# A change to a kernel

A Trainium2 kernel in raw Bass. Each change is traced through the code before it is run; then its result is given, and at the end why.

## The inputs

From the reference program:

~~~python
kernel_name = 'mk_sandwich_d1_jaxref_r8_cc53a6'
~~~

The reference program's inputs, by name, type and shape:

~~~text
L0_attn_x: float32 [1, 1024, 256]
L0_attn_w_norm: float32 [256]
L0_attn_W_in: float32 [1552, 256]
L0_attn_w_conv: float32 [512, 1, 4]
L0_attn_dt_bias: float32 [16]
L0_attn_A_log: float32 [16]
L0_attn_W_h2i: float32 [512, 16]
L0_attn_W_out: float32 [256, 512]
L0_ffn_gate_w: float32 [64, 256]
L0_ffn_e_bias: float32 [64]
L0_ffn_w1: float32 [64, 128, 256]
L0_ffn_w2: float32 [64, 256, 128]
L0_ffn_shared_up_w: float32 [512, 256]
L0_ffn_shared_down_w: float32 [256, 512]
~~~

## The kernel

This version passes the check below. Parts that the changes do not touch are left out, as marked.

~~~python
from contextlib import ExitStack
import numpy as np
import concourse.bass as bass
from concourse import mybir
P = 128
T, D = 1024, 256
NT = T // P
KD = D // P
DI, H, N, TAPS = 512, 16, 16, 4
CI = DI // P
HN = H * N
R = HN // P
HT = T // 2
HI = NT // 2
GT = 2
NGR = NT // GT
E, CAP, TOPK, NG, TOPG = 64, 64, 6, 8, 4
GE = E // NG
EI = 128
SHW = 512
SC = SHW // P
PAIRS = E // 2
# ... lines 23 to 32 stand in the diff
ACT = mybir.ActivationFunctionType
AX_X = mybir.AxisListType.X
XI0, DT0, B0, C0, Z0 = 0, CI, CI + R, CI + 2 * R, CI + 3 * R
NPROJ = Z0 + CI
C_ID = 0
C_SEL = C_ID + P
# ... lines 39 to 48 stand in the diff
    c[:, C_ID:C_ID + P] = np.eye(P)
    for q in range(2):
        col = np.arange(P)
        hit = (col[None, :] // 64 == q) & (p[:, None] // 32 == (col[None, :] % 64) // N)
        c[:, C_SEL + q * P:C_SEL + (q + 1) * P] = hit / 32.0
    c[:, C_TRI:C_TRI + P] = p[:, None] < p[None, :]
# ... lines 55 to 72 stand in the diff
        def sem(name):
            return ctx.enter_context(nc.semaphore(name))
        cst = sb("cst", [P, NCONST])
        ident = cst[:, C_ID:C_ID + P]
        ones_b = sb("ones_b", [P, P], BF16)
        tri_b = sb("tri_b", [P, P], BF16)
        x_sb = sb("x_sb", [P, NT, D])
        xl_sb = sb("xl_sb", [P, NT, D])
        xn_sb = sb("xn_sb", [P, NT, D])
        xT_sb = sb("xT_sb", [P, KD, T])
        xi_sb = sb("xi_sb", [P, CI, TAPS - 1 + T])
        cv_sb = sb("cv_sb", [P, CI, T])
        sz_sb = sb("sz_sb", [P, CI, T])
        b_sb = sb("b_sb", [P, R, T])
        c_sb = sb("c_sb", [P, R, T])
        sp_sb = sb("sp_sb", [P, R, T])
        dt_sb = sb("dt_sb", [P, R, T])
        da_sb = sb("da_sb", [P, R, T])
        win_sb = sb("win_sb", [P, KD, NPROJ * P])
        wh_sb = sb("wh_sb", [P, R, DI])
        wo_sb = sb("wo_sb", [P, CI, D])
        gw_sb = sb("gw_sb", [P, KD, E])
        eb_sb = sb("eb_sb", [P, E])
        su_sb = sb("su_sb", [P, KD, SHW])
        sd_sb = sb("sd_sb", [P, SC, D])
# ... lines 98 to 103 left out
        ring = sb("ring", [P, RING, 2, 2 * D])
        st = sb("st", [P, NT, 6])
        mv = sb("mv", [P, NT, 2])
        var = sb("var", [P, NT])
        rstd = sb("rstd", [P, NT])
        nmr = sb("nmr", [P, NT])
        msq = sb("msq", [P, NT])
        rms = sb("rms", [P, NT])
        std = sb("std", [P, NT])
# ... lines 113 to 132 stand in the diff
        gmask = dt_flat[:, 1408:1440]
        cmp_a = da_flat[:, 0:256]
        cmp_b = da_flat[:, 512:768]
        picked = da_flat[:, 1024:1536].rearrange("p (i e) -> p i e", e=E)
        keyt = da_flat[:, 1536:2048].rearrange("p (i h e) -> p i h e", i=HI, h=2)
# ... lines 138 to 167 stand in the diff
        ch_loaded = sem("ch_loaded")
        wh_loaded = sem("wh_loaded")
# ... lines 170 to 174 left out
        ring_loaded = [sem(f"ring_loaded{s}") for s in range(RING)]
# ... lines 176 to 181 left out
        ln_ready = sem("ln_ready")
# ... lines 183 to 185 left out
        proj_done = sem("proj_done")
# ... lines 187 to 204 left out
        xf_ready = sem("xf_ready")
        x1_ready = sem("x1_ready")
        xf_stored = sem("xf_stored")
# ... lines 208 to 214 left out
        keyt_ready = sem("keyt_ready")
        keys_in_psum = sem("keys_in_psum")
# ... lines 217 to 228 stand in the diff
        gT_ready = sem("gT_ready")
        up_done = sem("up_done")
# ... lines 231 to 249 stand in the diff
            sp.dma_start(ring[:, s, :, :].rearrange("p b n -> p (b n)"), w_exp[j, :, :]).then_inc(ring_loaded[s], 16)
        @block.sync
        def _(sp):
            for g in range(NGR):
                sp.dma_start(x_sb[:, GT * g:GT * (g + 1), :], x_v[:, GT * g:GT * (g + 1), :]).then_inc(x_loaded[g], 16)
                if g == 1:
                    sp.dma_start(cst[:], consts).then_inc(cst_loaded, 16)
            sp.dma_start(ch_sb[:], chan).then_inc(ch_loaded, 16)
            sp.dma_start(win_sb[:], w_in.rearrange("(k p) n -> p k n", p=P)).then_inc(win_loaded, 16)
            sp.dma_start(wh_sb[:], w_h2i.rearrange("(r p) n -> p r n", p=P)).then_inc(wh_loaded, 16)
            sp.dma_start(wo_sb[:], w_out.rearrange("(c p) n -> p c n", p=P)).then_inc(wo_loaded, 16)
            sp.dma_start(gw_sb[:], gate_w.rearrange("(k p) n -> p k n", p=P)).then_inc(gw_loaded, 16)
            sp.dma_start(eb_sb[:], e_bias).then_inc(eb_loaded, 16)
            sp.dma_start(su_sb[:], w_su.rearrange("(k p) n -> p k n", p=P)).then_inc(su_loaded, 16)
# ... lines 264 to 325 stand in the diff
            links = [0]
            def link(ins):
                links[0] += 1
                ins.then_inc(act_link, 1)
                act.wait_ge(act_link, links[0])
            roots = [0]
            act.wait_ge(warm_zeroed, 1)
            def root(src, g):
                roots[0] += 1
                act.wait_ge(var_ready, roots[0])
                a.activation(std[:, GT * g:GT * (g + 1)], src[:, GT * g:GT * (g + 1)], ACT.Sqrt).then_inc(std_ready, 1)
# ... lines 337 to 347 stand in the diff
            act.wait_ge(ch_loaded, 16)
            for h in range(2):
# ... lines 350 to 352 left out
                for k in range(KD):
                    act.wait_ge(xT_in_psum, KD * h + k + 1)
                    a.activation(xT_sb[:, k, HT * h:HT * (h + 1)], bank[KD * h + k][:], ACT.Copy,
                                 scale=w_norm[:, k:k + 1]).then_inc(xT_ready, 1)
            def softplus_and_decay(h):
                s = slice(HT * h, HT * (h + 1))
                for r in range(R):
                    act.wait_ge(dt_read, R * h + r + 1)
                    a.activation(sp_sb[:, r, s], bank[4 + (NPROJ * h + DT0 + r) % 4][:], ACT.Abs,
                                 bias=dt_bias[:, r:r + 1]).then_inc(abs_ready, 1)
                for r in range(R):
                    act.wait_ge(abs_ready, R * h + r + 1)
                    link(a.activation(sp_sb[:, r, s], sp_sb[:, r, s], ACT.Exp, scale=-1.0))
                for r in range(R):
                    a.activation(sp_sb[:, r, s], sp_sb[:, r, s], ACT.Ln, bias=1.0).then_inc(sp_ready, 1)
            def decay(h):
                s = slice(HT * h, HT * (h + 1))
                for r in range(R):
                    act.wait_ge(dt_ready, R * h + r + 1)
                    a.activation(da_sb[:, r, s], dt_sb[:, r, s], ACT.Exp, scale=neg_a[:, r:r + 1]).then_inc(da_ready, 1)
            def leave(h, m, dst, ready, func=ACT.Copy):
                n = NPROJ * h + m
                act.wait_ge(proj_done, n + 1)
                a.activation(dst, bank[4 + n % 4][:], func).then_inc(ready, 1)
            for h in range(2):
                s = slice(HT * h, HT * (h + 1))
# ... lines 379 to 386 left out
                for c in range(CI):
                    act.wait_ge(conv_ready, CI * h + c + 1)
                    a.activation(cv_sb[:, c, s], cv_sb[:, c, s], ACT.Silu).then_inc(xs_ready, 1)
                for c in range(CI):
                    leave(h, Z0 + c, sz_sb[:, c, s], z_ready, ACT.Silu)
            for h in range(2):
# ... lines 393 to 405 stand in the diff
                    a.activation(xT_sb[:, k, HT * h:HT * (h + 1)], bank[4 + k][:], ACT.Copy).then_inc(xfT_ready, 1)
                act.wait_ge(logits_done, h + 1)
                a.activation(score[:, HI * h:HI * (h + 1), :], bank[6][:, 0:HI * E].rearrange("p (i e) -> p i e", e=E),
                             ACT.Sigmoid).then_inc(score_ready, 1)
            for n in range(2 * SC):
                m, h = n % SC, n // SC
                act.wait_ge(up_s_done, n + 1)
                dst = hs_sb[:, m, HT * h:HT * (h + 1)]
# ... lines 414 to 437 stand in the diff
            links = [0]
            def link(ins):
                links[0] += 1
                ins.then_inc(dve_link, 1)
                dve.wait_ge(dve_link, links[0])
# ... lines 443 to 449 stand in the diff
                link(ins)
                s = slice(GT * g, GT * (g + 1))
                v.tensor_scalar(var[:, s], mv[:, s, 1], LN_EPS, None, ALU.add).then_inc(var_ready, 1)
            roots = [0]
            def shift(g):
                s = slice(GT * g, GT * (g + 1))
                roots[0] += 1
                dve.wait_ge(std_ready, roots[0])
                link(v.reciprocal(rstd[:, s], std[:, s]))
                v.scalar_tensor_tensor(out=nmr[:, s], in0=mv[:, s, 0], scalar=-1.0, in1=rstd[:, s],
                                       op0=ALU.mult, op1=ALU.mult).then_inc(nmr_ready, 1)
            def mean_square(g):
                s = slice(GT * g, GT * (g + 1))
                for i in range(GT * g, GT * (g + 1)):
                    dve.wait_ge(ln_ready, i + 1)
                    ins = v.scalar_tensor_tensor(out=xn_sb[:, i, :], in0=xl_sb[:, i, :], scalar=1.0 / D,
                                                 in1=xl_sb[:, i, :], op0=ALU.mult, op1=ALU.mult,
                                                 accum_out=msq[:, i:i + 1])
                link(ins)
                v.tensor_scalar(msq[:, s], msq[:, s], RMS_EPS, None, ALU.add).then_inc(var_ready, 1)
            def rms_norm(g):
                s = slice(GT * g, GT * (g + 1))
                roots[0] += 1
                dve.wait_ge(std_ready, roots[0])
                link(v.reciprocal(rms[:, s], std[:, s]))
                for i in range(GT * g, GT * (g + 1)):
# ... lines 476 to 489 stand in the diff
                s = slice(HT * h, HT * (h + 1))
                dve.wait_ge(xi_ready, CI * h + c + 1)
                link(v.tensor_scalar(cv_sb[:, c, s], xi_sb[:, c, HT * h:HT * h + HT], taps[:, c, 0:1], None, ALU.mult))
                for k in range(1, TAPS):
                    ins = v.scalar_tensor_tensor(out=cv_sb[:, c, s], in0=xi_sb[:, c, HT * h + k:HT * h + k + HT],
                                                 scalar=taps[:, c, k:k + 1], in1=cv_sb[:, c, s],
                                                 op0=ALU.mult, op1=ALU.add)
# ... lines 497 to 500 left out
            def step_size(h, r):
                s = slice(HT * h, HT * (h + 1))
                n = NPROJ * h + DT0 + r
                dve.wait_ge(proj_done, n + 1)
                src = bank[4 + n % 4][:]
                v.tensor_scalar(dt_sb[:, r, s], src, dt_bias[:, r:r + 1], 0.0, ALU.add, ALU.max)\
                    .then_inc(dt_read, 1)
            def scan(h, r):
                s = slice(HT * h, HT * (h + 1))
                dve.wait_ge(mean_done, R * h + r + 1)
                v.tensor_tensor(dt_sb[:, r, s], bank[R * h + r][:], dt_sb[:, r, s], ALU.mult).then_inc(mean_read, 1)
                dve.wait_ge(mean_read, R * h + r + 1)
                dve.wait_ge(b_ready, R * h + r + 1)
                link(v.tensor_tensor(b_sb[:, r, s], dt_sb[:, r, s], b_sb[:, r, s], ALU.mult))
# ... lines 515 to 518 left out
                v.tensor_tensor(c_sb[:, r, s], sp_sb[:, r, s], c_sb[:, r, s], ALU.mult).then_inc(hc_ready, 1)
            def take_steps(h):
# ... lines 521 to 526 left out
                for r in range(R):
                    dve.wait_ge(sp_ready, R * h + r + 1)
                    dve.wait_ge(dt_read, R * h + r + 1)
                    v.tensor_tensor(dt_sb[:, r, s], dt_sb[:, r, s], sp_sb[:, r, s], ALU.add).then_inc(dt_ready, 1)
# ... lines 531 to 538 left out
            def gate(h):
                s = slice(HT * h, HT * (h + 1))
                for c in range(CI):
                    dve.wait_ge(h2i_done, CI * h + c + 1)
                    dve.wait_ge(z_ready, CI * h + c + 1)
                    v.tensor_tensor(cv_sb[:, c, s], bank[4 + c][:], sz_sb[:, c, s], ALU.mult).then_inc(gated_ready, 1)
            def mixed(g):
                for i in range(GT * g, GT * (g + 1)):
                    dve.wait_ge(mix_done, i + 1)
# ... lines 548 to 557 stand in the diff
                shift(ga)
                mixed(gb)
                x1_stats(ga)
                shift(gb)
                shift(ga)
                x1_stats(gb)
                shift(gb)
            def flat(ap):
                return ap.rearrange("p i e -> p (i e)")
            def merge(first, low_first, last, low_last, hi, tmp, lo, sec):
                v.tensor_tensor(hi, first, last, ALU.max)
                v.tensor_tensor(tmp, first, last, ALU.min)
                link(v.tensor_tensor(lo, low_first, low_last, ALU.max))
                link(v.tensor_tensor(sec, tmp, lo, ALU.max))
            def route(h):
                s = slice(HI * h, HI * (h + 1))
                dve.wait_ge(score_ready, h + 1)
                link(v.tensor_tensor(biased[:, s, :], score[:, s, :], eb_sb[:].unsqueeze(1).to_broadcast([P, HI, E]),
                                     ALU.add))
                grp = flat(biased[:, s, :]).rearrange("p (g m) -> p g m", m=GE)
# ... lines 578 to 583 left out
                gs = g1[4].rearrange("p (i g) -> p i g", g=NG)
                cmp4 = [c.rearrange("p (i g o) -> p i g o", g=NG, o=NG) for c in (cmp_a, cmp_b)]
                other = gs.unsqueeze(2).to_broadcast([P, HI, NG, NG])
                own = gs.unsqueeze(3).to_broadcast([P, HI, NG, NG])
# ... lines 588 to 600 left out
                for i in range(HI * h, HI * (h + 1)):
                    ins = v.max(top8[:, i, :], masked[:, i, :])
                link(ins)
                for i in range(HI * h, HI * (h + 1)):
                    ins = v.match_replace(out=masked2[:, i, :], in_to_replace=top8[:, i, :], in_values=masked[:, i, :],
                                          imm_value=-2.0 * BIG)
                link(ins)
                v.tensor_tensor(sel_b[:, s, :], masked[:, s, 0:E], masked2[:, s, 0:E], ALU.not_equal)\
                    .then_inc(sel_ready, 1)
                dve.wait_ge(sel_ready, h + 1)
                link(v.tensor_tensor(picked[:, s, :], score[:, s, :], sel_b[:, s, :], ALU.mult))
                link(v.tensor_reduce(wsum[:, s], picked[:, s, :], AX_X, ALU.add))
# ... lines 613 to 619 left out
            link(v.tensor_scalar(wsum[:], wsum[:], 1e-20, None, ALU.add))
            link(v.reciprocal(norm[:], wsum[:]))
            dve.wait_ge(pos_done, 1)
            pos = bank[1][:].rearrange("p (i e) -> p i e", e=E)
            link(v.scalar_tensor_tensor(out=biased, in0=pos, scalar=float(CAP), in1=sel_b[:], op0=ALU.is_lt, op1=ALU.mult))
# ... lines 625 to 638 stand in the diff
                link(v.max(lists[:, 8 * n:8 * n + 8], src))
                if n < CAP // 8 - 1:
                    link(v.match_replace(out=work, in_to_replace=lists[:, 8 * n:8 * n + 8], in_values=src, imm_value=0.0))
                    src = work
            for b in range(2):
                par = cst[:, C_PAR + b:C_PAR + b + 1]
                v.tensor_scalar(ltab[0:E, b, :], lists[0:E, :], par[0:E], None, ALU.mult)
                ins = v.tensor_scalar(ltab[E:P, b, :], lists[E:P, ::-1], par[E:P], None, ALU.mult)
            ins.then_inc(ltab_ready, 1)
# ... lines 648 to 718 stand in the diff
            pe.wait_ge(cst_loaded, 16)
            for h in range(2):
                pe.wait_ge(xn_ready, HI * (h + 1))
                for k in range(KD):
                    for i in range(HI):
                        ins = t.transpose(bank[KD * h + k][:, P * i:P * (i + 1)],
                                          xn_sb[:, HI * h + i, P * k:P * (k + 1)], ident)
                    ins.then_inc(xT_in_psum, 1)
            def wait_left(n):
                h, m = divmod(n, NPROJ)
# ... lines 729 to 733 left out
            def project(h, first, last):
                for m in range(first, last):
                    n = NPROJ * h + m
                    if n >= 4:
                        wait_left(n - 4)
                    for k in range(KD):
                        ins = t.matmul(bank[4 + n % 4][:], win_sb[:, k, P * m:P * (m + 1)],
                                       xT_sb[:, k, HT * h:HT * (h + 1)], start=(k == 0), stop=(k == KD - 1))
                    ins.then_inc(proj_done, 1)
# ... lines 743 to 761 left out
            def transpose_and_score(h):
                for g in range(2 * h, 2 * h + 2):
                    pe.wait_ge(xf_ready, GT * (g + 1))
# ... lines 765 to 779 left out
            for h in range(2):
# ... lines 781 to 791 left out
                for i in range(HI * h, HI * (h + 1)):
                    if h:
                        pe.wait_ge(mix_read, i - HI + 1)
                    for c in range(CI):
                        ins = t.matmul(bank[i % HI][:, 0:D], cv_sb[:, c, P * i:P * (i + 1)], wo_sb[:, c, :],
# ... lines 797 to 800 left out
            for n in range(2 * SC):
                m, h = n % SC, n // SC
                if n >= 2:
                    pe.wait_ge(up_s_read, n - 1)
                for k in range(KD):
                    ins = t.matmul(bank[4 + n % 2][:], su_sb[:, k, P * m:P * (m + 1)],
                                   xT_sb[:, k, HT * h:HT * (h + 1)], start=(k == 0), stop=(k == KD - 1))
                ins.then_inc(up_s_done, 1)
            pe.wait_ge(consts_b, 2)
            pe.wait_ge(sel_ready, 2)
# ... lines 811 to 867 stand in the diff
                        transpose_slots(it, q + 1)
                    elif not last:
                        transpose_slots(it + 1, 0)
# ... lines 871 to 882 stand in the diff
    import concourse.bacc as bacc
    from concourse.bass_utils import run_bass_kernel_spmd
    W = np.asarray(L0_attn_W_in)
    o = 2 * DI + H
    rows = [W[DI:2 * DI], np.repeat(W[2 * DI:o], N, axis=0), W[o:o + HN], W[o + HN:], W[:DI]]
    w_in = np.concatenate(rows, axis=0).T
    def by_partition(a):
        return np.asarray(a).reshape(-1, P).T
    chan = np.concatenate([
        np.asarray(L0_attn_w_conv).reshape(CI, P, TAPS).transpose(1, 0, 2).reshape(P, CI * TAPS),
        by_partition(L0_attn_w_norm),
        by_partition(np.repeat(np.asarray(L0_attn_dt_bias), N)),
        by_partition(np.repeat(np.asarray(L0_attn_A_log), N))], axis=1)
    w1 = np.asarray(L0_ffn_w1).reshape(PAIRS, 2, EI, KD, P).transpose(0, 4, 1, 3, 2).reshape(PAIRS, P, 2, KD * EI)
    w2 = np.asarray(L0_ffn_w2).reshape(PAIRS, 2, D, EI).transpose(0, 3, 1, 2)
    arrays = {
        "x": np.asarray(L0_attn_x),
# ... lines 900 to 902 left out
        "w_h2i": np.repeat(np.asarray(L0_attn_W_h2i).T, N, axis=0),
        "w_out": np.asarray(L0_attn_W_out).T,
        "gate_w": np.asarray(L0_ffn_gate_w).T,
        "e_bias": np.tile(np.asarray(L0_ffn_e_bias)[None, :], (P, 1)),
# ... lines 907 to 918 left out
~~~

## The check

Each version is built for the chip and then run in the instruction-level simulator with its race detector on. The run must end, and the outputs must be finite and agree with the reference within bounds. A version can fail by a data race, a semaphore race, a deadlock, NaN or inf, wrong values, a read of memory that it has not written, or a refusal by the build. The simulator fills memory that was never written with NaN and refuses most reads of bytes that still belong to an earlier tile.

## Change 1, to the kernel above

~~~diff
--- before.py
+++ after.py
@@ -23,10 +23,10 @@
 RING = 8
 LN_EPS, RMS_EPS, SCALE = 1e-5, 1.1920929e-07, 2.5
 BIG = 1e30
-NSLOT = E * CAP
-YB = 4
-YG = 2 * TOPK
+ROW = D + E
+HOTS = 4
 F32 = mybir.dt.float32
+F32R = mybir.dt.float32r
 BF16 = mybir.dt.bfloat16
 U32 = mybir.dt.uint32
 ALU = mybir.AluOpType
@@ -39,10 +39,10 @@
 C_TRI = C_SEL + 2 * P
 C_KEY = C_TRI + P
 C_LOW = C_KEY + NT
-C_EB = C_LOW + NG * NG
-C_PAIR = C_EB + E
+C_PAIR = C_LOW + NG * NG
 C_PAR = C_PAIR + PAIRS
-NCONST = C_PAR + 2
+C_SIDE = C_PAR + 2
+NCONST = C_SIDE + 2
 def constants():
     c = np.zeros((P, NCONST), np.float32)
     p = np.arange(P)
@@ -55,18 +55,16 @@
     c[:, C_KEY:C_KEY + NT] = T - (p[:, None] + P * np.arange(NT)[None, :])
     g = np.arange(NG)
     c[:, C_LOW:C_LOW + NG * NG] = (g[None, :] < g[:, None]).reshape(-1)
-    c[:, C_EB:C_EB + E] = 64 * np.arange(E) + 1
+    c[:, C_SIDE:C_SIDE + 2] = (p[:, None] // CAP) == np.arange(2)[None, :]
     e = p % E
     c[:, C_PAIR:C_PAIR + PAIRS] = (e[:, None] // 2) == np.arange(PAIRS)[None, :]
     c[:, C_PAR:C_PAR + 2] = (e[:, None] % 2) == np.arange(2)[None, :]
     return c
 def program(nc, x, consts, w_in, chan, w_h2i, w_out, gate_w, e_bias, w_exp, w_su, w_sd, out):
-    xf_dram = nc.dram_tensor("xf_rows", [T, D], F32, kind="Internal").ap()
-    y_dram = nc.dram_tensor("slot_rows", [NSLOT + P, D], F32, kind="Internal").ap()
+    xf_dram = nc.dram_tensor("xf_rows", [T, ROW], F32, kind="Internal").ap()
     x_v = x.rearrange("b (i p) d -> p (b i) d", p=P)
     out_v = out.rearrange("b (i p) d -> p (b i) d", p=P)
     xf_v = xf_dram.rearrange("(i p) d -> p i d", p=P)
-    y_pairs = y_dram.rearrange("(j p) d -> j p d", p=P)
     with ExitStack() as ctx:
         def sb(name, shape, dt=F32):
             return ctx.enter_context(nc.sbuf_tensor(name, shape, dt))
@@ -113,20 +111,17 @@
         warm = sb("warm", [P, 3])
         hs_sb = xi_sb[:, :, 0:T]
         sz_flat = sz_sb[:, :, :].rearrange("p c t -> p (c t)")
-        xg = sz_flat[:, 0:2048].rearrange("p (s d) -> p s d", s=RING)
-        y_sb = sz_flat[:, 2048:2048 + YB * D].rearrange("p (s d) -> p s d", s=YB)
-        xgT = sz_flat[:, 3072:3584].rearrange("p (s n) -> p s n", s=2)
-        hr = sz_flat[:, 3584:3840].rearrange("p (s c) -> p s c", s=2)
-        hx = sz_flat[:, 3840:4096].rearrange("p (s c) -> p s c", s=2)
+        xg = sz_flat[:, 0:RING * ROW].rearrange("p (s d) -> p s d", s=RING)
+        xgT = sz_flat[:, 2560:3072].rearrange("p (s n) -> p s n", s=2)
+        hr = sz_flat[:, 3072:3328].rearrange("p (s c) -> p s c", s=2)
+        hx = sz_flat[:, 3328:3584].rearrange("p (s c) -> p s c", s=2)
         sp_flat = sp_sb[:, :, :].rearrange("p r t -> p (r t)")
         dt_flat = dt_sb[:, :, :].rearrange("p r t -> p (r t)")
         da_flat = da_sb[:, :, :].rearrange("p r t -> p (r t)")
         b_flat = b_sb[:, :, :].rearrange("p r t -> p (r t)")
-        yg = cv_sb[:, :, :].rearrange("p c t -> p (c t)")[:, 0:YG * D].rearrange("p (s d) -> p s d", s=YG)
+        token_no = win_sb[:, 0, 0:T]
         score = sp_flat[:, 0:512].rearrange("p (i e) -> p i e", e=E)
         biased = sp_flat[:, 512:1024].rearrange("p (i e) -> p i e", e=E)
-        slotk = sp_flat[:, 1024:1536].rearrange("p (i e) -> p i e", e=E)
-        gatek = sp_flat[:, 1536:2048].rearrange("p (i e) -> p i e", e=E)
         t4 = [dt_flat[:, 128 * n:128 * n + 128].rearrange("p (g m) -> p g m", m=4) for n in range(2)]
         t2 = [dt_flat[:, 512 + 64 * n:576 + 64 * n].rearrange("p (g m) -> p g m", m=2) for n in range(4)]
         g1 = [dt_flat[:, 1024 + 32 * n:1056 + 32 * n] for n in range(5)]
@@ -138,30 +133,23 @@
         masked = b_flat[:, 0:NT * (E + 2)].rearrange("p (i e) -> p i e", e=E + 2)
         masked2 = b_flat[:, 544:544 + NT * (E + 2)].rearrange("p (i e) -> p i e", e=E + 2)
         top8 = b_flat[:, 1100:1100 + 8 * NT].rearrange("p (i k) -> p i k", k=8)
-        slot8 = b_flat[:, 1164:1164 + 8 * NT].rearrange("p (i k) -> p i k", k=8)
-        ebn = b_flat[:, 1228:1228 + E]
         work = b_flat[:, 1300:1300 + HT]
         c_flat = c_sb[:, :, :].rearrange("p r t -> p (r t)")
         lists = c_flat[:, 0:CAP]
         ltab = c_flat[:, 64:192].rearrange("p (b c) -> p b c", b=2)
         tokf = c_flat[:, 192:192 + PAIRS]
-        junk = c_flat[:, 256:256 + TOPK * E].rearrange("p (k e) -> p k e", e=E)
         sel_b = sb("sel_b", [P, NT, E], BF16)
-        wk = sb("wk", [P, NT, 8])
         wsum = sb("wsum", [P, NT])
         norm = sb("norm", [P, NT])
         tok_u = sb("tok_u", [P, PAIRS], U32)
-        slot_u = sb("slot_u", [P, NT * 8], U32)
-        fst = sb("fst", [P, 2, 6])
-        fmv = sb("fmv", [P, 2, 2])
-        fva = sb("fva", [P, 2])
-        fsd = sb("fsd", [P, 2])
-        frs = sb("frs", [P, 2])
-        fnm = sb("fnm", [P, 2])
-        acc = sb("acc", [P, 2, D])
-        lnf = sb("lnf", [P, 2, D])
-        zrow = sb("zrow", [P, D])
+        hot = sb("hot", [P, HOTS, T], F32R)
+        y_parts = sb("y_parts", [P, 2, 2, D], F32R)
+        gate_s = sb("gate_s", [P, RING])
+        gate2 = sb("gate2", [P, RING, 2])
         bank = [ctx.enter_context(nc.psum_tensor(f"bank{n}", [P, 512], F32)) for n in range(8)]
+        total = [bank[4 + i // 2][:, D * (i % 2):D * (i % 2 + 1)] for i in range(NT)]
+        def rows(buf):
+            return [buf[:, i, :] for i in range(NT)]
         x_loaded = [sem(f"x_loaded{g}") for g in range(NGR)]
         cst_loaded = sem("cst_loaded")
         win_loaded = sem("win_loaded")
@@ -217,12 +205,11 @@
         ltab_ready = sem("ltab_ready")
         tokens_done = sem("tokens_done")
         tok_ready = sem("tok_ready")
-        slot_ready = sem("slot_ready")
+        gates_ready = sem("gates_ready")
+        token_no_ready = sem("token_no_ready")
         up_s_done = sem("up_s_done")
         up_s_read = sem("up_s_read")
         hs_ready = sem("hs_ready")
-        down_s_done = sem("down_s_done")
-        shared_ready = sem("shared_ready")
         warm_zeroed = sem("warm_zeroed")
         gathered = [sem(f"gathered{s}") for s in range(RING)]
         gT_done = sem("gT_done")
@@ -231,19 +218,14 @@
         relu_ready = sem("relu_ready")
         hid_ready = sem("hid_ready")
         down_done = sem("down_done")
-        y_ready = sem("y_ready")
-        y_stored = [sem(f"y_stored{s}") for s in range(YB)]
-        zrow_ready = sem("zrow_ready")
-        zrow_stored = sem("zrow_stored")
-        yg_loaded = [sem(f"yg_loaded{s}") for s in range(YG)]
-        row_added = sem("row_added")
-        wk_done = sem("wk_done")
-        fin_link = sem("fin_link")
-        lnf_ready = sem("lnf_ready")
-        fvar_ready = sem("fvar_ready")
-        fsd_ready = sem("fsd_ready")
-        fnm_ready = sem("fnm_ready")
+        gate_ready = sem("gate_ready")
+        hot_ready = sem("hot_ready")
+        y_high_ready = sem("y_high_ready")
+        y_low_ready = sem("y_low_ready")
+        added = sem("added")
+        sum_done = sem("sum_done")
         fin_ready = sem("fin_ready")
+        fin_last = sem("fin_last")
         out_stored = sem("out_stored")
         block = ctx.enter_context(nc.Block())
         def load_slot(sp, s, j):
@@ -264,62 +246,54 @@
             sp.dma_start(sd_sb[:], w_sd.rearrange("(c p) n -> p c n", p=P)).then_inc(sd_loaded, 16)
             for s in range(RING):
                 load_slot(sp, s, s)
-            sp.wait_ge(zrow_ready, 1)
-            sp.dma_start(y_pairs[NSLOT // P, :, :], zrow[:]).then_inc(zrow_stored, 16)
             for h in range(2):
                 sp.wait_ge(xf_ready, HI * (h + 1))
-                sp.dma_start(xf_v[:, HI * h:HI * (h + 1), :], xn_sb[:, HI * h:HI * (h + 1), :]).then_inc(xf_stored, 16)
+                sp.dma_start(xf_v[:, HI * h:HI * (h + 1), 0:D], xn_sb[:, HI * h:HI * (h + 1), :]).then_inc(xf_stored, 16)
+            sp.wait_ge(gates_ready, 1)
+            sp.dma_start(xf_v[:, :, D:ROW], picked).then_inc(xf_stored, 16)
             with sp.Fori(0, PAIRS // RING - 1) as it:
                 for q in range(RING):
-                    sp.wait_ge(y_ready, it * RING + (q + 1))
-                    sp.dma_start(y_pairs[bass.ds(it * RING + q, 1), :, :].rearrange("a p d -> (a p) d"),
-                                 y_sb[:, q % YB, :]).then_inc(y_stored[q % YB], 16)
+                    sp.wait_ge(down_done, it * RING + (q + 1))
                     sp.dma_start(ring[:, q, :, :].rearrange("p b n -> p (b n)"),
                                  w_exp[bass.ds(it * RING + (RING + q), 1), :, :].rearrange("a p n -> (a p) n"))\
                         .then_inc(ring_loaded[q], 16)
-            for q in range(RING):
-                j = PAIRS - RING + q
-                sp.wait_ge(y_ready, j + 1)
-                sp.dma_start(y_pairs[j, :, :], y_sb[:, q % YB, :]).then_inc(y_stored[q % YB], 16)
-            with sp.Fori(0, NT // 2) as it:
-                for u in range(2):
-                    sp.wait_ge(fin_ready, it * 2 + (u + 1))
-                    sp.dma_start(out_v[:, bass.ds(it * 2 + u, 1), :], x_sb[:, bass.ds(it * 2 + u, 1), :])\
-                        .then_inc(out_stored, 16)
-            sp.wait_ge(out_stored, 16 * NT)
+            for g in range(NGR):
+                if g < NGR - 1:
+                    sp.wait_ge(fin_ready, g + 1)
+                else:
+                    sp.wait_ge(fin_last, 1)
+                sp.dma_start(out_v[:, GT * g:GT * (g + 1), :], x_sb[:, GT * g:GT * (g + 1), :]).then_inc(out_stored, 16)
+            sp.wait_ge(out_stored, 16 * NGR)
         @block.gpsimd
         def _(pool):
             g = nc.gpsimd
             g.memset(xi_sb[:, :, 0:TAPS - 1], 0.0).then_inc(pads_zeroed, 1)
             g.memset(warm[:, 0:1], 0.0).then_inc(warm_zeroed, 1)
             g.memset(ones_b[:], 1.0).then_inc(consts_b, 1)
-            g.memset(zrow[:], 0.0).then_inc(zrow_ready, 1)
             pool.wait_ge(cst_loaded, 16)
             g.tensor_copy(tri_b[:], cst[:, C_TRI:C_TRI + P]).then_inc(consts_b, 1)
+            pool.wait_ge(proj_done, 2 * NPROJ)
+            g.iota(token_no, pattern=[[1, T]], base=0, channel_multiplier=0,
+                   allow_small_or_imprecise_dtypes=True).then_inc(token_no_ready, 1)
             for g in range(NGR):
                 pool.wait_ge(ln_ready, NT + GT * (g + 1))
                 gs = slice(GT * g, GT * (g + 1))
                 nc.gpsimd.tensor_tensor(out=x_sb[:, gs, :], in0=x_sb[:, gs, :], in1=xl_sb[:, gs, :], op=ALU.add)\
                     .then_inc(x1_ready, 1)
             pool.wait_ge(tok_ready, 1)
-            pool.wait_ge(xf_stored, 32)
+            pool.wait_ge(xf_stored, 48)
             for j in range(PAIRS):
                 if j >= RING:
                     pool.wait_ge(gT_done, j - RING + 1)
+                    pool.wait_ge(gate_ready, j - RING + 1)
                 pool.indirect_dma_start(out=xg[:, j % RING, :], out_offset=None, in_=xf_dram,
                                         in_offset=bass.IndirectOffsetOnAxis(ap=tok_u[:, j:j + 1], axis=0))\
                     .then_inc(gathered[j % RING], 16)
-            pool.wait_ge(slot_ready, 1)
-            for s in range(YB):
-                pool.wait_ge(y_stored[s], 16 * (PAIRS // YB))
-            pool.wait_ge(zrow_stored, 16)
-            for n in range(NT * TOPK):
-                if n >= YG:
-                    pool.wait_ge(row_added, n - YG + 1)
-                col = 8 * (n // TOPK) + n % TOPK
-                pool.indirect_dma_start(out=yg[:, n % YG, :], out_offset=None, in_=y_dram,
-                                        in_offset=bass.IndirectOffsetOnAxis(ap=slot_u[:, col:col + 1], axis=0))\
-                    .then_inc(yg_loaded[n % YG], 16)
+            for g in range(NGR - 1):
+                pool.wait_ge(ln_ready, 2 * NT + GT * (g + 1))
+                gs = slice(GT * g, GT * (g + 1))
+                nc.gpsimd.tensor_tensor(out=x_sb[:, gs, :], in0=x_sb[:, gs, :], in1=xl_sb[:, gs, :], op=ALU.add)\
+                    .then_inc(fin_ready, 1)
         @block.scalar
         def _(act):
             a = nc.scalar
@@ -337,11 +311,11 @@
             def normalise(dst, src, g, n, ready):
                 act.wait_ge(nmr_ready, n)
                 for i in range(GT * g, GT * (g + 1)):
-                    a.activation(dst[:, i, :], src[:, i, :], ACT.Identity, bias=nmr[:, i:i + 1],
+                    a.activation(dst[:, i, :], src[i], ACT.Identity, bias=nmr[:, i:i + 1],
                                  scale=rstd[:, i:i + 1]).then_inc(ready, 1)
             root(var, 0)
             for g in range(NGR):
-                normalise(xl_sb, x_sb, g, g + 1, ln_ready)
+                normalise(xl_sb, rows(x_sb), g, g + 1, ln_ready)
                 if g + 1 < NGR:
                     root(var, g + 1)
                 root(msq, g)
@@ -393,13 +367,13 @@
                 ga, gb = 2 * h, 2 * h + 1
                 n = NGR + 2 * ga
                 root(var, ga)
-                normalise(xl_sb, xn_sb, ga, n + 1, ln_ready)
+                normalise(xl_sb, rows(xn_sb), ga, n + 1, ln_ready)
                 root(var, gb)
                 root(var, ga)
-                normalise(xl_sb, xn_sb, gb, n + 2, ln_ready)
-                normalise(xn_sb, x_sb, ga, n + 3, xf_ready)
+                normalise(xl_sb, rows(xn_sb), gb, n + 2, ln_ready)
+                normalise(xn_sb, rows(x_sb), ga, n + 3, xf_ready)
                 root(var, gb)
-                normalise(xn_sb, x_sb, gb, n + 4, xf_ready)
+                normalise(xn_sb, rows(x_sb), gb, n + 4, xf_ready)
                 a.activation(warm[:, 1 + h:2 + h], warm[:, 0:1], ACT.Sigmoid)
                 for k in range(KD):
                     act.wait_ge(xfT_in_psum, KD * h + k + 1)
@@ -414,24 +388,31 @@
                 a.activation(dst, bank[4 + n % 2][:], ACT.Relu).then_inc(up_s_read, 1)
                 act.wait_ge(up_s_read, n + 1)
                 a.activation(dst, dst, ACT.Square).then_inc(hs_ready, 1)
-            for i in range(NT):
-                act.wait_ge(down_s_done, i + 1)
-                a.activation(xl_sb[:, i, :], bank[6 + i % 2][:, 0:D], ACT.Copy).then_inc(shared_ready, 1)
-            with act.Fori(0, PAIRS // RING) as it:
+            def y_high(q, j):
+                act.wait_ge(down_done, j + 1)
+                act.wait_ge(gate_ready, j + 1)
+                if not (type(j) is int and j < 2):
+                    act.wait_ge(added, j - 1)
+                a.activation(y_parts[:, q % 2, 0, :], bank[1][:, 0:D], ACT.Copy, scale=gate_s[:, q:q + 1])\
+                    .then_inc(y_high_ready, 1)
+            def expert_steps(it):
                 for q in range(RING):
                     act.wait_ge(gT_done, it * RING + (q + 1))
-                    a.activation(xgT[:, q % 2, :], bank[q % 2][:, 0:D], ACT.Copy)\
+                    a.activation(xgT[:, q % 2, :], bank[3 * (q % 2)][:, 0:D], ACT.Copy)\
                         .then_inc(gT_ready, 1)
                     act.wait_ge(up_done, it * RING + (q + 1))
-                    a.activation(hr[:, q % 2, :], bank[2 + q % 2][:, 0:P], ACT.Relu).then_inc(relu_ready, 1)
-            with act.Fori(0, NT // 2) as it:
-                for u in range(2):
-                    act.wait_ge(fvar_ready, it * 2 + (u + 1))
-                    a.activation(fsd[:, u:u + 1], fva[:, u:u + 1], ACT.Sqrt)\
-                        .then_inc(fsd_ready, 1)
-                    act.wait_ge(fnm_ready, it * 2 + (u + 1))
-                    a.activation(lnf[:, u, :], acc[:, u, :], ACT.Identity, bias=fnm[:, u:u + 1],
-                                 scale=frs[:, u:u + 1]).then_inc(lnf_ready, 1)
+                    a.activation(hr[:, q % 2, :], bank[2][:, 0:P], ACT.Relu).then_inc(relu_ready, 1)
+                    if q or type(it) is not int:
+                        y_high((q - 1) % RING, it * RING + (q - 1))
+            expert_steps(0)
+            with act.Fori(1, PAIRS // RING) as it:
+                expert_steps(it)
+            y_high(RING - 1, PAIRS - 1)
+            root(var, 0)
+            for g in range(NGR):
+                normalise(xl_sb, total, g, 3 * NGR + g + 1, ln_ready)
+                if g + 1 < NGR:
+                    root(var, g + 1)
         @block.vector
         def _(dve):
             v = nc.vector
@@ -443,7 +424,7 @@
             def stats(buf, g):
                 tiles = range(GT * g, GT * (g + 1))
                 for i in tiles:
-                    ins = v.bn_stats(st[:, i, :], buf[:, i, :])
+                    ins = v.bn_stats(st[:, i, :], buf[i])
                 link(ins)
                 for i in tiles:
                     ins = v.bn_aggr(mv[:, i, :], st[:, i, :])
@@ -476,14 +457,14 @@
                     v.tensor_scalar(xn_sb[:, i, :], xl_sb[:, i, :], rms[:, i:i + 1], None, ALU.mult)\
                         .then_inc(xn_ready, 1)
             dve.wait_ge(x_loaded[0], 16)
-            stats(x_sb, 0)
+            stats(rows(x_sb), 0)
             for g in range(NGR):
                 shift(g)
                 if g:
                     rms_norm(g - 1)
                 if g + 1 < NGR:
                     dve.wait_ge(x_loaded[g + 1], 16)
-                    stats(x_sb, g + 1)
+                    stats(rows(x_sb), g + 1)
                 mean_square(g)
             rms_norm(NGR - 1)
             def convolve(h, c):
@@ -548,10 +529,10 @@
                     v.tensor_tensor(xn_sb[:, i, :], bank[i % HI][:, 0:D], xl_sb[:, i, :], ALU.add)\
                         .then_inc(mix_read, 1)
                 dve.wait_ge(mix_read, GT * (g + 1))
-                stats(xn_sb, g)
+                stats(rows(xn_sb), g)
             def x1_stats(g):
                 dve.wait_ge(x1_ready, g + 1)
-                stats(x_sb, g)
+                stats(rows(x_sb), g)
             def layer_norms(h):
                 ga, gb = 2 * h, 2 * h + 1
                 mixed(ga)
@@ -625,14 +606,9 @@
             keep_h = biased.rearrange("p (h i) e -> p i h e", h=2)
             key_h = cst[:, C_KEY:C_KEY + NT].rearrange("p (h i) -> p i h", h=2).unsqueeze(3).to_broadcast([P, HI, 2, E])
             v.tensor_tensor(keyt, keep_h, key_h, ALU.mult).then_inc(keyt_ready, 1)
-            v.tensor_tensor(slotk[:, 0:HI, :], pos[:, 0:HI, :],
-                            cst[:, C_EB:C_EB + E].unsqueeze(1).to_broadcast([P, HI, E]), ALU.add)
-            link(v.scalar_tensor_tensor(out=ebn, in0=bank[2][:, 0:E], scalar=float(CAP - 1), in1=cst[:, C_EB:C_EB + E],
-                                        op0=ALU.add, op1=ALU.add))
-            link(v.scalar_tensor_tensor(out=slotk[:, HI:NT, :], in0=pos[:, HI:NT, :], scalar=-1.0,
-                                        in1=ebn.unsqueeze(1).to_broadcast([P, HI, E]), op0=ALU.mult, op1=ALU.add))
-            link(v.tensor_tensor(slotk, slotk, biased, ALU.mult))
-            v.tensor_tensor(gatek, picked, biased, ALU.mult)
+            v.scalar_tensor_tensor(out=picked, in0=picked, scalar=SCALE,
+                                   in1=norm[:].unsqueeze(2).to_broadcast([P, NT, E]), op0=ALU.mult, op1=ALU.mult)\
+                .then_inc(gates_ready, 1)
             dve.wait_ge(keys_in_psum, 1)
             src = bank[3][:]
             for n in range(CAP // 8):
@@ -648,71 +624,41 @@
             dve.wait_ge(tokens_done, 1)
             link(v.tensor_scalar(tokf, bank[3][:, 0:PAIRS], -1.0, float(T), ALU.mult, ALU.add))
             v.tensor_scalar(tok_u[:], tokf, float(T - 1), None, ALU.min).then_inc(tok_ready, 1)
-            for i in range(NT):
-                ins = v.max(slot8[:, i, :], slotk[:, i, :])
-            link(ins)
-            s8 = flat(slot8)
-            link(v.tensor_scalar(flat(top8), s8, 0.0, float(NSLOT + 1), ALU.is_equal, ALU.mult))
-            v.scalar_tensor_tensor(out=slot_u[:], in0=s8, scalar=-1.0, in1=flat(top8), op0=ALU.add, op1=ALU.add)\
-                .then_inc(slot_ready, 1)
+            def y_low(q, j):
+                dve.wait_ge(y_high_ready, j + 1)
+                v.scalar_tensor_tensor(out=y_parts[:, q % 2, 1, :], in0=bank[1][:, 0:D], scalar=gate_s[:, q:q + 1],
+                                       in1=y_parts[:, q % 2, 0, :].bitcast(F32), op0=ALU.mult, op1=ALU.subtract)\
+                    .then_inc(y_low_ready, 1)
             def expert_steps(it):
                 for q in range(RING):
+                    dve.wait_ge(gathered[q], it * 16 + 16)
+                    v.scalar_tensor_tensor(out=gate2[:, q, :], in0=xg[:, q, bass.ds(it * 2 * RING + (D + 2 * q), 2)], scalar=1.0,
+                                           in1=cst[:, C_SIDE:C_SIDE + 2], op0=ALU.mult, op1=ALU.mult,
+                                           accum_out=gate_s[:, q:q + 1]).then_inc(gate_ready, 1)
+                    if not (type(it) is int and q < HOTS):
+                        dve.wait_ge(added, it * RING + (q - HOTS + 1))
+                    v.tensor_scalar(hot[:, q % HOTS, :], token_no, tokf[:, bass.ds(it * RING + q, 1)], None,
+                                    ALU.is_equal).then_inc(hot_ready, 1)
                     dve.wait_ge(relu_ready, it * RING + (q + 1))
-                    v.tensor_tensor(hx[:, q % 2, :], hr[:, q % 2, :], bank[2 + q % 2][:, 0:P], ALU.mult)\
+                    v.tensor_tensor(hx[:, q % 2, :], hr[:, q % 2, :], bank[2][:, 0:P], ALU.mult)\
                         .then_inc(hid_ready, 1)
-                    dve.wait_ge(down_done, it * RING + (q + 1))
-                    if not (type(it) is int and q < YB):
-                        dve.wait_ge(y_stored[q % YB], 16 * ((RING // YB) * it + q // YB))
-                    v.tensor_copy(y_sb[:, q % YB, :], bank[4 + q % 2][:, 0:D]).then_inc(y_ready, 1)
-                    if q % 4 == 1:
-                        tile = bass.ds(it * 2 + q // 4, 1)
-                        for k in range(TOPK):
-                            v.scalar_tensor_tensor(
-                                out=junk[:, k, :], in0=slotk[:, tile, :].rearrange("p i e -> p (i e)"),
-                                scalar=slot8[:, tile, k:k + 1].rearrange("p i e -> p (i e)"),
-                                in1=gatek[:, tile, :].rearrange("p i e -> p (i e)"),
-                                op0=ALU.is_equal, op1=ALU.mult,
-                                accum_out=wk[:, tile, k:k + 1].rearrange("p i e -> p (i e)")).then_inc(wk_done, 1)
+                    if q or type(it) is not int:
+                        y_low((q - 1) % RING, it * RING + (q - 1))
+            dve.wait_ge(token_no_ready, 1)
             expert_steps(0)
             with dve.Fori(1, PAIRS // RING) as it:
                 expert_steps(it)
-            dve.wait_ge(wk_done, NT * TOPK)
-            link(v.scalar_tensor_tensor(out=wk[:, :, 0:TOPK], in0=wk[:, :, 0:TOPK], scalar=SCALE,
-                                        in1=norm[:].unsqueeze(2).to_broadcast([P, NT, TOPK]), op0=ALU.mult, op1=ALU.mult))
-            with dve.Fori(0, NT // 2) as it:
-                own = [0]
-                OWN = 8
-                def step(ins):
-                    own[0] += 1
-                    ins.then_inc(fin_link, 1)
-                    dve.wait_ge(fin_link, it * OWN + own[0])
-                for u in range(2):
-                    tile = bass.ds(it * 2 + u, 1)
-                    for k in range(TOPK):
-                        q = u * TOPK + k
-                        dve.wait_ge(yg_loaded[q], it * 16 + 16)
-                        w = wk[:, tile, k:k + 1].rearrange("p i e -> p (i e)")
-                        if k == 0:
-                            v.tensor_scalar(acc[:, u, :], yg[:, q, :], w, None, ALU.mult).then_inc(row_added, 1)
-                        else:
-                            v.scalar_tensor_tensor(out=acc[:, u, :], in0=yg[:, q, :], scalar=w, in1=acc[:, u, :],
-                                                   op0=ALU.mult, op1=ALU.add).then_inc(row_added, 1)
-                        dve.wait_ge(row_added, it * YG + (q + 1))
-                    dve.wait_ge(shared_ready, it * 2 + (u + 1))
-                    step(v.tensor_tensor(acc[:, u, :], acc[:, u, :], xl_sb[:, tile, :].rearrange("p i d -> p (i d)"),
-                                         ALU.add))
-                    step(v.bn_stats(fst[:, u, :], acc[:, u, :]))
-                    v.memset(junk[:, u, 0:1], 0.0)
-                    step(v.bn_aggr(fmv[:, u, :], fst[:, u, :]))
-                    v.tensor_scalar(fva[:, u:u + 1], fmv[:, u, 1:2], LN_EPS, None, ALU.add).then_inc(fvar_ready, 1)
-                    dve.wait_ge(fsd_ready, it * 2 + (u + 1))
-                    step(v.reciprocal(frs[:, u:u + 1], fsd[:, u:u + 1]))
-                    v.scalar_tensor_tensor(out=fnm[:, u:u + 1], in0=fmv[:, u, 0:1], scalar=-1.0, in1=frs[:, u:u + 1],
-                                           op0=ALU.mult, op1=ALU.mult).then_inc(fnm_ready, 1)
-                    dve.wait_ge(lnf_ready, it * 2 + (u + 1))
-                    x1 = x_sb[:, tile, :].rearrange("p i d -> p (i d)")
-                    v.tensor_tensor(x1, x1, lnf[:, u, :], ALU.add).then_inc(fin_ready, 1)
-                assert own[0] == OWN
+            y_low(RING - 1, PAIRS - 1)
+            dve.wait_ge(sum_done, 1)
+            stats(total, 0)
+            for g in range(NGR):
+                shift(g)
+                if g + 1 < NGR:
+                    dve.wait_ge(sum_done, g + 2)
+                    stats(total, g + 1)
+            dve.wait_ge(ln_ready, 3 * NT)
+            last = slice(GT * (NGR - 1), NT)
+            v.tensor_tensor(x_sb[:, last, :], x_sb[:, last, :], xl_sb[:, last, :], ALU.add).then_inc(fin_last, 1)
         @block.tensor
         def _(pe):
             t = nc.tensor
@@ -811,57 +757,63 @@
             t.matmul(bank[1][:], tri_b[:], sel_b[:].rearrange("p i e -> p (i e)"), start=True, stop=False)
             for i in range(NT - 1):
                 rest = NT - 1 - i
-                t.matmul(bank[1][:, E * (i + 1):E * NT].rearrange("p (i e) -> p i e", e=E), ones_b[:],
+                ins = t.matmul(bank[1][:, E * (i + 1):E * NT].rearrange("p (i e) -> p i e", e=E), ones_b[:],
                          sel_b[:, i, :].unsqueeze(1).to_broadcast([P, rest, E]), start=False, stop=(rest == 1))
-            for i in range(HI):
-                ins = t.matmul(bank[2][:, 0:E], ones_b[:], sel_b[:, i, :], start=(i == 0), stop=(i == HI - 1))
             ins.then_inc(pos_done, 1)
             pe.wait_ge(keyt_ready, 1)
             for i in range(HI):
                 ins = t.transpose(bank[3][:, P * i:P * (i + 1)], keyt[:, i, :, :].rearrange("p h e -> p (h e)"), ident)
             ins.then_inc(keys_in_psum, 1)
             pe.wait_ge(sd_loaded, 16)
+            pe.wait_ge(up_s_read, 2 * SC)
             for i in range(NT):
                 if i == NT - 1:
                     pe.wait_ge(ltab_ready, 1)
                     t.matmul(bank[3][:, 0:PAIRS], ltab.rearrange("p b c -> p (b c)"), cst[:, C_PAIR:C_PAIR + PAIRS],
                              start=True, stop=True).then_inc(tokens_done, 1)
                 pe.wait_ge(hs_ready, SC * (i // HI + 1))
-                if i >= 2:
-                    pe.wait_ge(shared_ready, i - 1)
                 for m in range(SC):
-                    ins = t.matmul(bank[6 + i % 2][:, 0:D], hs_sb[:, m, P * i:P * (i + 1)], sd_sb[:, m, :],
-                                   start=(m == 0), stop=(m == SC - 1))
-                ins.then_inc(down_s_done, 1)
+                    t.matmul(total[i], hs_sb[:, m, P * i:P * (i + 1)], sd_sb[:, m, :],
+                             start=(m == 0 and i % 2 == 0), stop=False)
             def transpose_slots(it, q):
-                s = q % 2
                 pe.wait_ge(gathered[q], it * 16 + 16)
                 if not (type(it) is int and it * RING + q < 2):
                     pe.wait_ge(gT_ready, it * RING + (q - 1))
                 for k in range(KD):
-                    ins = t.transpose(bank[s][:, P * k:P * (k + 1)], xg[:, q, P * k:P * (k + 1)], ident)
+                    ins = t.transpose(bank[3 * (q % 2)][:, P * k:P * (k + 1)], xg[:, q, P * k:P * (k + 1)], ident)
                 ins.then_inc(gT_done, 1)
             def up(it, q):
                 s = q % 2
                 pe.wait_ge(ring_loaded[q], it * 16 + 16)
                 pe.wait_ge(gT_ready, it * RING + (q + 1))
-                if not (type(it) is int and it * RING + q < 2):
-                    pe.wait_ge(hid_ready, it * RING + (q - 1))
+                if not (type(it) is int and it * RING + q < 1):
+                    pe.wait_ge(hid_ready, it * RING + q)
                 for b in range(2):
                     for k in range(KD):
-                        ins = t.matmul(bank[2 + s][:, CAP * b:CAP * (b + 1)], ring[:, q, b, P * k:P * (k + 1)],
+                        ins = t.matmul(bank[2][:, CAP * b:CAP * (b + 1)], ring[:, q, b, P * k:P * (k + 1)],
                                        xgT[:, s, P * k + CAP * b:P * k + CAP * (b + 1)],
                                        start=(k == 0), stop=(k == KD - 1))
                 ins.then_inc(up_done, 1)
             def down(q, j):
                 s = q % 2
                 pe.wait_ge(hid_ready, j + 1)
-                if not (type(j) is int and j < 2):
-                    pe.wait_ge(y_ready, j - 1)
+                if not (type(j) is int and j < 1):
+                    pe.wait_ge(y_low_ready, j)
                 for b in range(2):
-                    ins = t.matmul(bank[4 + s][CAP * b:CAP * (b + 1), 0:D], hx[:, s, CAP * b:CAP * (b + 1)],
+                    ins = t.matmul(bank[1][CAP * b:CAP * (b + 1), 0:D], hx[:, s, CAP * b:CAP * (b + 1)],
                                    ring[:, q, b, D:2 * D], start=True, stop=True)
                 ins.then_inc(down_done, 1)
+            def add(q, j, last=False):
+                pe.wait_ge(hot_ready, j + 1)
+                pe.wait_ge(y_low_ready, j + 1)
+                for i in range(NT):
+                    for part in range(2):
+                        ins = t.matmul(total[i], hot[:, q % HOTS, P * i:P * (i + 1)], y_parts[:, q % 2, part, :],
+                                       start=False, stop=last and i % 2 == 1 and part == 1)
+                    if last and i % 2:
+                        ins.then_inc(sum_done, 1)
+                if not last:
+                    ins.then_inc(added, 1)
             def expert_steps(it, last=False):
                 for q in range(RING):
                     if q + 1 < RING:
@@ -871,12 +823,16 @@
                     up(it, q)
                     if q or type(it) is not int or it:
                         down((q - 1) % RING, it * RING + (q - 1))
+                    if q > 1 or type(it) is not int or it:
+                        add((q - 2) % RING, it * RING + (q - 2))
             transpose_slots(0, 0)
             expert_steps(0)
             with pe.Fori(1, PAIRS // RING - 1) as it:
                 expert_steps(it)
             expert_steps(PAIRS // RING - 1, last=True)
             down(RING - 1, PAIRS - 1)
+            add(RING - 2, PAIRS - 2)
+            add(RING - 1, PAIRS - 1, last=True)
 def kernel(L0_attn_x, L0_attn_w_norm, L0_attn_W_in, L0_attn_w_conv, L0_attn_dt_bias, L0_attn_A_log, L0_attn_W_h2i,
            L0_attn_W_out, L0_ffn_gate_w, L0_ffn_e_bias, L0_ffn_w1, L0_ffn_w2, L0_ffn_shared_up_w,
            L0_ffn_shared_down_w):
~~~

### Trace

1. Hunks in order.
- Constants: `ROW` = 320, `HOTS` = 4, `F32R`; `C_EB` goes, `C_SIDE` comes, `NCONST` = 620.
- DRAM: `xf_dram` becomes [1024, 320]; `y_dram` goes.
- Views: `xg`, `xgT`, `hr`, `hx` move inside `sz_flat`; `token_no` aliases `win_sb`.
- Tensors: `hot`, `y_parts`, `gate_s`, `gate2` are added; `total[i]` lies in banks 4 to 7.
- Semaphores: `gates_ready`, `token_no_ready`, `gate_ready`, `hot_ready`, `y_high_ready`, `y_low_ready`, `added`, `sum_done`, `fin_last` are added.
- Sync: stores `picked`, reloads the ring on `down_done`, stores the output per group.
- GpSimd: `iota`, an extra gather wait, final adds.
- ScalarE: `y_high`, banks 0/3 and 2, final `normalise`.
- VectorE: gates, `hot`, `y_low`, final statistics.
- TensorE: shared down into `total`, `down` into bank 1, `add`.

2. SBUF space, in bytes per partition. `cst` 2480, `ones_b` and `tri_b` 512, three x tiles 24576, `xT_sb` 8192, `xi_sb` 16432, `cv_sb` and `sz_sb` 32768, five R tiles 40960, `win_sb` 14336, `wh_sb`, `wo_sb`, `su_sb`, `sd_sb` 16384, `gw_sb` and `eb_sb` 768, `ring` 32768, `sel_b` 1024, `hot` 16384, `y_parts` 4096: sum 211680. The small printed tensors add 748, giving 212428. Lines 98 to 103 are left out; `chan` has 22 columns, 88 bytes. The Trainium skill, "SBUF — State Buffer", gives about 208 KiB usable. Roughly 300 bytes stay free before padding. It fits, narrowly.

3. Views. `xg` spans 0:2560, `xgT` 2560:3072, `hr` 3072:3328, `hx` 3328:3584; all are disjoint and below 4096. `NPROJ` = 14, so `win_sb[:, 0, :]` has 1792 columns for 1024 token numbers. Is `win_sb` overwritten while still read? `pool.wait_ge(proj_done, 2 * NPROJ)` waits for all 28 projections, and `dve.wait_ge(token_no_ready, 1)` precedes the first read. `g` still names the engine at the `iota`, which stands before the loop that rebinds it.

4. Gate columns. `picked` is scaled in place after the linked `tensor_reduce` and the linked `norm`; its neighbour writes `keyt` at 1536:2048, outside 1024:1536. Sync waits `gates_ready`. Three DMAs share `xf_stored`, and the only printed wait is the full 48, so all 320 columns have landed before any gather. The gate read starts at 256 + 16·it + 2q: pair 0 reads 256:258, pair 13 reads 282:284, pair 31 reads 318:320. Slot partition b·64 + c belongs to expert 2j + b, and `C_SIDE` picks column p // 64. An empty slot has `tokf` = 1024, which equals no token number, so its `hot` row is zero, and its gathered row 1023 is finite. Dropped tokens appear in no list.

5. Reuse of `xg` and `gate_s`. Gather j ≥ 8 waits `gT_done` and `gate_ready` at j − 7, which covers both readers of the slot. Can gate j overwrite `gate_s[:, q]` under `y_low(j−8)`? In step j − 1 VectorE waited `added` ≥ j − 4, and `add(j−5)` had waited `y_low_ready` ≥ j − 4. For j = 8 that is 4, past `y_low(0)`, which itself followed `y_high(0)`. The same-engine read in `y_low` is ordered through `gate_ready` and then `y_high_ready`.

6. Banks 0 and 3. Bank 3 is read by the `tokf` instruction, which is linked before `tok_ready`; the transpose of pair 1 waits `gathered[1]`, downstream of it. Transpose j waits `gT_ready` ≥ j − 1, the copy of pair j − 2 out of the same bank. `xgT[j % 2]` is rewritten after `gT_done` j + 1, issued behind `up(j−2)`; the Trainium skill, "PSUM — Partial Sum Buffer", states that matmuls complete in program order.

7. Bank 2. `up(j)` waits `hid_ready` ≥ j, the product of pair j − 1, which waited the relu. ScalarE and VectorE therefore read the bank in turn and before the next write. `hx[j % 2]` is rewritten after `up(j)`, issued behind `down(j−2)`.

8. Bank 1. The `pos` read is linked before `keyt_ready`, which TensorE waits. `pos_done` now rides on the last matmul of the loop. `down(j)` waits `y_low_ready` ≥ j; `y_low(j−1)` waited `y_high_ready` ≥ j. No two engines touch the bank together.

9. `y_parts` and `hot`. `y_high(j)` waits `added` ≥ j − 1, that is `add(j−2)`, the last reader of that parity: j = 2 needs 1, j = 31 needs 30. `hot` for j waits `added` ≥ j − 3: j = 4 needs 1, j = 8 needs 5, j = 31 needs 28. `added` reaches 31, so each value is met.

10. Is there a cycle? TensorE step j issues transpose(j+1), up(j), down(j−1), add(j−2). ScalarE step j needs up(j), down(j−1) and add(j−3). VectorE step j needs gather j, add(j−4), relu(j) and y_high(j−1). `up(j)` needs copy(j), which stands behind y_high(j−2), fed by TensorE step j − 1. `down(j−1)` and `add(j−2)` need y_low(j−2), from VectorE step j − 1. Each wait points backwards. The ring reload waits `down_done` j + 1, after both readers of the slot, for j = 0 to 23.

11. Accumulation in `total`. Tiles 2g and 2g + 1 share bank 4 + g in disjoint columns. Only the even tile's first matmul has `start`; it clears the bank's bits, and the odd tile's first matmul overwrites. The PSUM page names this idiom as working. During the expert loop the starting matmuls target banks 0 to 3 only. Earlier readers: banks 4 and 5 are covered by `pe.wait_ge(up_s_read, 2 * SC)`; the sigmoid on bank 6 precedes `sel_ready` 2. The removed `shared_ready` wait guarded a reuse that is gone.

12. Tail. `sum_done` rises at i = 1, 3, 5, 7. Statistics of group g read bank 4 + g after g + 1, while TensorE writes later banks; `normalise` reads bank 4 + g after `nmr_ready`, while VectorE reads bank 5 + g. `nmr_ready` stands at 4 + 8 = 12, so 13 to 16 match. Both `roots` counters stand at 16 and go to 20. `ln_ready` stands at 16: GpSimd waits 18, 20, 22 and VectorE 24. GpSimd touches only SBUF, tiles 0 to 5; VectorE adds tiles 6 and 7. `out_stored` ends at 64.

13. Float32r operands. Both operands of `add` are `F32R` and are written by engines under that type. The high part plus the remainder restores the gated row, and `hot` holds 0 or 1. The Trainium skill does not say whether ScalarE and VectorE outputs of this type are refused; the printed lines show no violation.

14. Weighing. No race, cycle or wrong index follows from the printed lines. The possible failures are refusals by the build: the SBUF margin of under 500 bytes first, then the float32r outputs. The riskiest new access is the first write of `total` into banks 4 and 5, closed by `pe.wait_ge(up_s_read, 2 * SC)`. The forecast is a pass.

Verdict before the run: it passes the check (chance of passing: 66 in 100).

### Result

The version passed the check.

## Why change 1 passed

A near version failed with a data race:

~~~text
RaceCondition: Single-core race (core 0)
WRITE(gate2) without proper synchronization with prior op WRITE(gate2) which is DVE instruction #269, but this WRITE is only synchronized with DVE instructions through #268.
Prior Instruction I-1264 : DVE TensorScalarPtr wait:S[gathered0]>=16 out=[dt.float32@gate2_set:[[2, 128], [1, 2]], dt.float32@gate_s_set:[[8, 128], [1, 1]]] in=[dt.float32@sz_sb_set+256:[[4096, 128], [1, 2]], 1, dt.float32@cst_set+618:[[620, 128], [1, 2]]] op0=AluOpType.mult reverse0=False op1=AluOpType.mult reverse1=False apply_transpose=False is_tensor_scalar_addr=False is_scalar_tensor_tensor=True is_tensor_tensor_scan=False negate_second_output=False  update:S[gate_ready]++1
[cut]
~~~

From that version to this one:

~~~diff
--- before.py
+++ after.py
@@ -146,5 +146,5 @@
         y_parts = sb("y_parts", [P, 2, 2, D], F32R)
         gate_s = sb("gate_s", [P, RING])
-        gate2 = sb("gate2", [P, 2])
+        gate2 = sb("gate2", [P, RING, 2])
         bank = [ctx.enter_context(nc.psum_tensor(f"bank{n}", [P, 512], F32)) for n in range(8)]
         total = [bank[4 + i // 2][:, D * (i % 2):D * (i % 2 + 1)] for i in range(NT)]
@@ -633,5 +633,5 @@
                 for q in range(RING):
                     dve.wait_ge(gathered[q], it * 16 + 16)
-                    v.scalar_tensor_tensor(out=gate2[:], in0=xg[:, q, bass.ds(it * 2 * RING + (D + 2 * q), 2)], scalar=1.0,
+                    v.scalar_tensor_tensor(out=gate2[:, q, :], in0=xg[:, q, bass.ds(it * 2 * RING + (D + 2 * q), 2)], scalar=1.0,
                                            in1=cst[:, C_SIDE:C_SIDE + 2], op0=ALU.mult, op1=ALU.mult,
                                            accum_out=gate_s[:, q:q + 1]).then_inc(gate_ready, 1)
@@ -810,5 +810,5 @@
                     for part in range(2):
                         ins = t.matmul(total[i], hot[:, q % HOTS, P * i:P * (i + 1)], y_parts[:, q % 2, part, :],
-                                       start=False, stop=last and part == 1)
+                                       start=False, stop=last and i % 2 == 1 and part == 1)
                     if last and i % 2:
                         ins.then_inc(sum_done, 1)
~~~

The weak place is the gate instruction in VectorE's `expert_steps`. Besides `gate_s[:, q:q + 1]` it writes `gate2`, a by-product that no printed line reads.

The rule comes from the message: two VectorE writes of the same bytes need proper synchronization between them, even on one engine. The near version declared `gate2` as `[P, 2]` and wrote `gate2[:]` for each pair. Prior instruction I-1264 (`gathered0>=16`, `sz_sb_set+256`, `cst_set+618`) is the gate of pair 0, number 269. The later write is cut off; it is likely pair 1's gate. Between the two, VectorE waits on `relu_ready` 1 and `gathered[1]`, which trace back to `tok_ready`, raised by the instruction just before gate 0. That fits "through #268".

This version declares `[P, RING, 2]` and writes `gate2[:, q, :]`, so a slot is rewritten eight pairs later. That rewrite is ordered: gather j waits on `pool.wait_ge(gate_ready, j - RING + 1)`, which gate j − 8 raises on completion (value 1 for j = 8, 24 for j = 31), and gate j waits on `gathered[q]`.

The Trainium skill, "VectorE: DVE Perf Modes", warns about same-engine read-after-write and does not say that write-after-write is unsafe. With no reader of `gate2`, harm on a chip looks unlikely (not run).

The trace in hindsight. Step 5 came closest to deciding it: it quoted the gather's wait on `gate_ready` at j − 7 and closed the rewrite of `gate_s`. It never asked about `gate2`, written by the same instruction and ordered by the same chain. Step 14 named banks 4 and 5 as the riskiest access; the near version failed on `gate2`.

The result settles both open doubts for the build: the space fits (212428 bytes counted plus 88, so roughly 300 spare before padding) and the `F32R` outputs are accepted. Step 2 rested on left-out declarations. Step 11 gave no earlier reader for bank 7, and part of that code is left out.

To carry over. When a change adds an instruction kept only for its `accum_out` inside an unrolled loop, trace the throwaway `out` buffer too: each rewrite needs a semaphore chain from the previous write or an explicit drain after it, or a slot per trip that an existing chain already covers.
